# A change to a kernel

A Trainium2 kernel in Tile for eight cores. Each change is traced through the code before it is run; then its result is given, and at the end why.

## The reference

~~~python
import numpy as np
import jax
import jax.numpy as jnp
def _softmax(x, axis=-1):
    return jax.nn.softmax(x, axis=axis)
def _gelu(x):
    return jax.nn.gelu(x, approximate=True)
def _silu(x):
    return jax.nn.silu(x)
def _sigmoid(x):
    return jax.nn.sigmoid(x)
def _layernorm(x, axis=-1, eps=1e-05):
    m = jnp.mean(x, axis=axis, keepdims=True)
    v = jnp.var(x, axis=axis, keepdims=True)
    return (x - m) / jnp.sqrt(v + eps)
def _scatter_add(tgt, idx, src, axis=0):
    return tgt.at[idx].add(src)
def _segment_sum(src, seg, n):
    return jax.ops.segment_sum(src, seg, n)
kernel_name = 'mk_prb_d1_jaxref_r4_4f3c0f'
def setup_float32(seed: int=0):
    np.random.seed(seed)
    _w = jnp.asarray
    def _L0_attn_setup():
        import jax, jax.numpy as jnp
        import numpy as np
        N_HEADS = 16
        MAX_DIST = 64
        key = jax.random.key(0)
        ks = jax.random.split(key, 7)
        B, S, D = (16, 128, 256)
        hd = D // N_HEADS
        num_rel = 2 * MAX_DIST + 1
        s = 0.02
        return {'x': jax.random.normal(ks[0], (B, S, D), dtype=jnp.float32), 'Wq': jax.random.normal(ks[1], (D, D), dtype=jnp.float32) * s, 'Wk': jax.random.normal(ks[2], (D, D), dtype=jnp.float32) * s, 'Wv': jax.random.normal(ks[3], (D, D), dtype=jnp.float32) * s, 'Eq': jax.random.normal(ks[4], (num_rel, hd), dtype=jnp.float32) * s, 'Ek': jax.random.normal(ks[5], (num_rel, hd), dtype=jnp.float32) * s, 'Ev': jax.random.normal(ks[6], (num_rel, hd), dtype=jnp.float32) * s}
    _L0_attn_in = _L0_attn_setup()
    def _L0_ffn_setup():
        import jax, jax.numpy as jnp
        import numpy as np
        NUM_EXPERTS = 8
        NUM_SELECTED = 2
        EXPERT_CAPACITY = 128
        NUM_GROUPS = 8
        def _routing(xg, w_router):
            G, T, H = xg.shape
            logits = jnp.einsum('gth,he->gte', xg, w_router)
            probs = jax.nn.softmax(logits, axis=-1)
            _gate, idx = jax.lax.top_k(probs, NUM_SELECTED)
            idx_kt = jnp.swapaxes(idx, 1, 2).reshape(G, -1)
            expert_mask = jax.nn.one_hot(idx_kt, NUM_EXPERTS, dtype=jnp.int32)
            priority = jnp.cumsum(expert_mask, axis=1) * expert_mask - 1
            priority = priority.reshape(G, NUM_SELECTED, T, NUM_EXPERTS)
            priority = jnp.swapaxes(priority, 1, 2).max(axis=2)
            dispatch = jax.nn.one_hot(priority, EXPERT_CAPACITY, dtype=xg.dtype)
            combine = probs[..., None] * dispatch
            return (dispatch, combine)
        key = jax.random.key(0)
        k1, k2, k3, k4 = jax.random.split(key, 4)
        B, S, H, F = (8, 512, 256, 1024)
        return {'x': jax.random.normal(k1, (B, S, H), jnp.float32), 'w_router': jax.random.normal(k2, (H, NUM_EXPERTS), jnp.float32) * 0.02, 'wi': jax.random.normal(k3, (NUM_EXPERTS, H, F), jnp.float32) * 0.02, 'wo': jax.random.normal(k4, (NUM_EXPERTS, F, H), jnp.float32) * 0.02}
    _L0_ffn_in = _L0_ffn_setup()
    _d = {'L0_attn_x': _L0_attn_in['x'], 'L0_attn_Wq': _L0_attn_in['Wq'], 'L0_attn_Wk': _L0_attn_in['Wk'], 'L0_attn_Wv': _L0_attn_in['Wv'], 'L0_attn_Eq': _L0_attn_in['Eq'], 'L0_attn_Ek': _L0_attn_in['Ek'], 'L0_attn_Ev': _L0_attn_in['Ev'], 'L0_ffn_w_router': _L0_ffn_in['w_router'], 'L0_ffn_wi': _L0_ffn_in['wi'], 'L0_ffn_wo': _L0_ffn_in['wo']}
    _x0 = _d['L0_attn_x']
    _d['L0_attn_x'] = jax.random.normal(jax.random.fold_in(jax.random.key(0), 1), (8, 1024, 256), dtype=_x0.dtype)
    del _x0
    return _d
def reference_float32(L0_attn_x, L0_attn_Wq, L0_attn_Wk, L0_attn_Wv, L0_attn_Eq, L0_attn_Ek, L0_attn_Ev, L0_ffn_w_router, L0_ffn_wi, L0_ffn_wo):
    def _L0_attn_ref(x, Wq, Wk, Wv, Eq, Ek, Ev):
        import jax, jax.numpy as jnp
        import numpy as np
        N_HEADS = 16
        MAX_DIST = 64
        B, S, D = x.shape
        H = N_HEADS
        hd = D // H
        r = jnp.arange(S)
        rel = jnp.clip(r[:, None] - r[None, :], -MAX_DIST, MAX_DIST) + MAX_DIST
        def proj(W):
            return jnp.einsum('bsd,de->bse', x, W).reshape(B, S, H, hd).transpose(0, 2, 1, 3)
        q, k, v = (proj(Wq), proj(Wk), proj(Wv))
        a_q = Eq[rel]
        a_k = Ek[rel]
        a_v = Ev[rel]
        content = jnp.einsum('bhld,bhmd->bhlm', q, k)
        rel_k = jnp.einsum('bhld,lmd->bhlm', q, a_k)
        rel_q = jnp.einsum('bhmd,lmd->bhlm', k, a_q)
        pos_pos = jnp.einsum('lmd,lmd->lm', a_q, a_k)
        scale = 1.0 / hd ** 0.5
        logits = (content + rel_k + rel_q + pos_pos) * scale
        attn = jax.nn.softmax(logits, axis=-1)
        out = jnp.einsum('bhlm,bhmd->bhld', attn, v) + jnp.einsum('bhlm,lmd->bhld', attn, a_v)
        return out.transpose(0, 2, 1, 3).reshape(B, S, D)
    def _L0_ffn_ref(x, w_router, wi, wo):
        import jax, jax.numpy as jnp
        import numpy as np
        NUM_EXPERTS = 8
        NUM_SELECTED = 2
        EXPERT_CAPACITY = 128
        NUM_GROUPS = 8
        def _routing(xg, w_router):
            G, T, H = xg.shape
            logits = jnp.einsum('gth,he->gte', xg, w_router)
            probs = jax.nn.softmax(logits, axis=-1)
            _gate, idx = jax.lax.top_k(probs, NUM_SELECTED)
            idx_kt = jnp.swapaxes(idx, 1, 2).reshape(G, -1)
            expert_mask = jax.nn.one_hot(idx_kt, NUM_EXPERTS, dtype=jnp.int32)
            priority = jnp.cumsum(expert_mask, axis=1) * expert_mask - 1
            priority = priority.reshape(G, NUM_SELECTED, T, NUM_EXPERTS)
            priority = jnp.swapaxes(priority, 1, 2).max(axis=2)
            dispatch = jax.nn.one_hot(priority, EXPERT_CAPACITY, dtype=xg.dtype)
            combine = probs[..., None] * dispatch
            return (dispatch, combine)
        B, S, H = x.shape
        T = B * S // NUM_GROUPS
        xg = x.reshape(NUM_GROUPS, T, H)
        dispatch, combine = _routing(xg, w_router)
        expert_in = jnp.einsum('gth,gtec->gech', xg, dispatch)
        h = jax.nn.gelu(jnp.einsum('gech,ehf->gecf', expert_in, wi))
        expert_out = jnp.einsum('gecf,efh->gech', h, wo)
        out = jnp.einsum('gech,gtec->gth', expert_out, combine)
        return out.reshape(B, S, H)
    x = L0_attn_x
    xn = _layernorm(x, axis=-1)
    x = x + _L0_attn_ref(xn, L0_attn_Wq, L0_attn_Wk, L0_attn_Wv, L0_attn_Eq, L0_attn_Ek, L0_attn_Ev) + _L0_ffn_ref(xn, L0_ffn_w_router, L0_ffn_wi, L0_ffn_wo)
    return x
_drawn_inputs = setup_float32
def setup_float32(seed=0):
    import zlib
    import numpy as np
    out = dict(_drawn_inputs(seed))
    spreads = {}
    factors = {'L0_attn_Wq': 8.0,
     'L0_attn_Wk': 8.0,
     'L0_attn_Wv': 5.299,
     'L0_attn_Eq': 8.0,
     'L0_attn_Ek': 8.0,
     'L0_attn_Ev': 3.396,
     'L0_ffn_w_router': 2.834,
     'L0_ffn_wi': 2.693}
    for name, (base, spread) in spreads.items():
        noise = np.random.default_rng([zlib.crc32(name.encode()), seed]).standard_normal(out[name].shape)
        drawn = base * np.exp(spread * noise) if base else spread * noise
        out[name] = jnp.asarray(drawn.astype(out[name].dtype))
    for name, factor in factors.items():
        out[name] = (out[name] * factor).astype(out[name].dtype)
    return out
def setup_inputs():
    return {k: jnp.asarray(v).astype(jnp.bfloat16) for k, v in setup_float32(0).items()}
def reference(**inputs):
    out = reference_float32(**{k: v.astype(jnp.float32) for k, v in inputs.items()})
    return jax.tree.map(lambda v: v.astype(jnp.bfloat16), out)
~~~

## The kernel

This version passes the check below. Parts that the changes do not touch are left out, as marked.

~~~python
import concourse.bass as bass
from concourse import mybir
# ... lines 3 to 8 stand in the diff
RW = 32 * 192 + 64
def input_shard_spec():
    return {"L0_attn_x": (("core_a", "core_b", "hbm"), None, None)}
def kernel(tc, ins, outs):
    from contextlib import ExitStack
    nc = tc.nc
    V, S, G, PE = nc.vector, nc.scalar, nc.gpsimd, nc.tensor
    x_d = ins["L0_attn_x"]
    out = outs[0]
    def mm(o, lhsT, rhs, start=True, stop=True):
# ... lines 19 to 24 stand in the diff
        base = es.enter_context(tc.sbuf_pool(name="base", bufs=1))
        lgp = es.enter_context(tc.psum_pool(name="lgp", bufs=2))
        pop = es.enter_context(tc.psum_pool(name="pop", bufs=1))
        msp = es.enter_context(tc.psum_pool(name="msp", bufs=3))
        def bank(name="mb"):
            return msp.tile([128, 512], F32, name=name, tag="mb")
        mo = ExitStack()
        mpool = mo.enter_context(tc.sbuf_pool(name="mpool", bufs=1, side="right"))
        eo_ = ExitStack()
        early = eo_.enter_context(tc.sbuf_pool(name="early", bufs=1, side="right"))
        xt = base.tile([128, 8, 256], BF, name="xt")
        xv = x_d[0].rearrange("(t p) d -> p t d", p=128)
        for c in range(4):
            nc.sync.dma_start(out=xt[:, 2 * c:2 * c + 2, :], in_=xv[:, 2 * c:2 * c + 2, :])
        Er, Eb = {}, {}
        for nm in ("q", "k", "v"):
            d = ins["L0_attn_E" + nm]
            Er[nm] = early.tile([128, 16], BF, name="Er" + nm)
            nc.scalar.dma_start(out=Er[nm][:], in_=d[0:128, :])
            Eb[nm] = early.tile([128, 2, 16], BF, name="Eb" + nm)
            nc.scalar.dma_start(out=Eb[nm][:, 0, :], in_=d[0:1, :].partition_broadcast(128))
            nc.scalar.dma_start(out=Eb[nm][:, 1, :], in_=d[128:129, :].partition_broadcast(128))
        Er1q = early.tile([128, 16], BF, name="Er1q")
        nc.scalar.dma_start(out=Er1q[:], in_=ins["L0_attn_Eq"][1:129, :])
        Wraw = {}
        for nm in ("q", "k", "v"):
            Wraw[nm] = early.tile([128, 2, 256], BF, name="W" + nm)
            nc.sync.dma_start(out=Wraw[nm][:], in_=ins["L0_attn_W" + nm][:, :].rearrange("(k p) e -> p k e", p=128))
        wr = early.tile([128, 2, 8], BF, name="wr")
        nc.sync.dma_start(out=wr[:], in_=ins["L0_ffn_w_router"][:, :].rearrange("(k p) e -> p k e", p=128))
        ident = base.tile([128, 128], BF, name="ident")
        identL = base.tile([128, 128], BF, name="identL")
        identR = base.tile([128, 128], BF, name="identR")
# ... lines 58 to 64 stand in the diff
                        base=0, channel_multiplier=1)
        G.affine_select(out=anti[:], in_=ones[:], pattern=[[1, 128]], compare_op=ALU.is_equal, fill=0.0,
                        base=-127, channel_multiplier=1)
        G.memset(mneg["q"][:], -1.0)
        G.memset(mneg["k"][:], -1.0)
        G.affine_select(out=mneg["q"][:], in_=mneg["q"][:], pattern=[[1, 128]], compare_op=ALU.is_ge, fill=0.0,
                        base=-127, channel_multiplier=1)
        G.affine_select(out=mneg["k"][0:64], in_=mneg["k"][0:64], pattern=[[1, 128]], compare_op=ALU.is_ge, fill=0.0,
                        base=-63, channel_multiplier=1)
        G.affine_select(out=mneg["k"][64:128], in_=mneg["k"][64:128], pattern=[[1, 128]], compare_op=ALU.is_ge,
# ... lines 75 to 81 stand in the diff
        V.tensor_copy(identR[64:128, 64:128], ident[64:128, 64:128])
        pidx = base.tile([128, 1], I32, name="pidx")
        pmod = base.tile([128, 1], I32, name="pmod")
        rowc = base.tile([128, 2], F32, name="rowc")
        G.iota(pidx[:], pattern=[[0, 1]], base=0, channel_multiplier=1)
        V.tensor_single_scalar(pmod[:], pidx[:], 31, op=ALU.bitwise_and)
        V.tensor_scalar(rowc[:, 0:1], pmod[:], 17.0, None, op0=ALU.is_equal)
        V.tensor_scalar(rowc[:, 1:2], pmod[:], 16.0, None, op0=ALU.is_equal)
        A = {nm: base.tile([128, 4, 1024], BF, name="A" + nm) for nm in ("q0", "q1", "k0", "k1")}
        Vt = [base.tile([128, 8, 288], BF, name=f"V{i}") for i in range(2)]
        EVT = base.tile([128, 256, 16], BF, name="EVT")
        EVC = base.tile([128, 64, 2, 16], BF, name="EVC")
        OT = base.tile([128, 4, 1024], BF, name="OT")
# ... lines 95 to 109 stand in the diff
            V.memset(s_[:, 64:].rearrange("p (n c) -> p n c", c=192)[:, :, 128:192], 0.0)
        for i in range(2):
            V.memset(Vt[i][:], 1.0)
        st = early.tile([128, 8, 6], F32, name="st")
        mv = early.tile([128, 8, 2], F32, name="mv")
        rstd = early.tile([128, 8], F32, name="rstd")
        nmr = early.tile([128, 8], F32, name="nmr")
        epst = early.tile([128, 1], F32, name="epst")
        V.memset(epst[:], 1e-5)
        for t in range(8):
            V.bn_stats(st[:, t, :], xt[:, t, :])
# ... lines 121 to 123 left out
        V.scalar_tensor_tensor(nmr[:], mv[:, :, 0], -1.0, rstd[:], op0=ALU.mult, op1=ALU.mult)
        xh = mpool.tile([128, 8, 256], BF, name="xh")
        xhT = early.tile([128, 2, 1024], BF, name="xhT")
        xlT = early.tile([128, 2, 1024], BF, name="xlT")
        Wp = {}
        for nm in ("q", "k"):
            Wp[nm] = early.tile([128, 2, 16, 32], BF, name="Wp" + nm)
            G.memset(Wp[nm][:], 0.0)
            for k in range(2):
                G.tensor_copy(Wp[nm][:, k, :, 0:16], Wraw[nm][:, k, :].rearrange("p (h d) -> p h d", d=16))
        Dd = {}
        for nm in ("q", "k", "v"):
            Dd[nm] = early.tile([128, 2, 16], BF, name="D" + nm)
            for i in range(2):
                V.tensor_tensor(Dd[nm][:, i, :], Er[nm][:], Eb[nm][:, i, :], op=ALU.subtract)
        Dq1 = early.tile([128, 16], BF, name="Dq1")
        V.tensor_tensor(Dq1[:], Er1q[:], Eb["q"][:, 0, :], op=ALU.subtract)
        ppt = early.tile([128, 2, 16], F32, name="ppt")
# ... lines 142 to 154 left out
        for n, (tab, mov) in enumerate(((TK, anti), (TQ, ident))):
            tp = bank("tp")
# ... lines 157 to 172 left out
        for hf in range(2):
            for k in range(2):
                tp = bank("tp")
# ... lines 176 to 179 left out
        def proj(g):
            for a, nm in enumerate(("k", "q")):
                b0 = 2 if nm == "k" else 0
                for hf in range(2):
                    pj = bank("pj")
                    for k in range(2):
                        mm(pj[:], Wp[nm][:, k, 4 * g:4 * g + 4, :], xhT[:, k, hf * 512:(hf + 1) * 512], k == 0, k == 1)
                    for i in range(2):
                        dst = A[nm + str(i)][:, g, hf * 512:(hf + 1) * 512]
                        bv = bvec[:, b0 + i:b0 + i + 1]
                        if i == 0:
                            S.activation(dst, pj[:], ACTF.Identity, bias=bv)
                        else:
                            V.tensor_scalar(dst, pj[:], bv, None, op0=ALU.add)
        proj(0)
        for t in range(8):
            pj = bank("pj")
            for k in range(2):
                mm(pj[:, 0:256], xhT[:, k, t * 128:(t + 1) * 128], Wraw["v"][:, k, :], k == 0, k == 1)
            for i in range(2):
                V.tensor_tensor(Vt[i][:, t, 0:272].rearrange("p (h d) -> p h d", d=17)[:, :, 0:16],
                                pj[:, 0:256].rearrange("p (h d) -> p h d", d=16),
                                Eb["v"][:, i:i + 1, :].to_broadcast([128, 16, 16]), op=ALU.add)
        def ev_tables():
            zt = early.tile([128, 16], BF, name="zt")
# ... lines 205 to 209 left out
            G.memset(EVC[:], 0.0)
            for i, sc in enumerate((scr0[:, :], scr1[:, :])):
                er = early.tile([128, 128, 16], BF, name="er")
                nc.sync.dma_start(out=er[:], in_=bass.AP(tensor=sc.tensor, offset=sc.offset + 16,
                                                         ap=[[16, 128], [16, 128], [1, 16]]))
                for c4 in range(4):
                    tp = bank("tp")
                    mm(tp[:], anti[:], er[:, c4 * 32:c4 * 32 + 32, :])
                    S.copy(EVT[:, i * 128 + c4 * 32:i * 128 + c4 * 32 + 32, :],
# ... lines 219 to 226 stand in the diff
                for tt in range(2):
                    t = t2 * 2 + tt
                    xf = early.tile([128, 256], F32, name="xf", bufs=2)
                    xl = early.tile([128, 256], BF, name="xl", bufs=2)
                    G.tensor_scalar(xf[:], xt[:, t, :], mv[:, t, 0:1], rstd[:, t:t + 1],
                                    op0=ALU.subtract, op1=ALU.mult)
                    G.tensor_tensor(xl[:], xf[:], xh[:, t, :], op=ALU.subtract)
                    for k in range(2):
                        mm(tp[:, k * 256 + tt * 128:k * 256 + (tt + 1) * 128], xl[:, k * 128:(k + 1) * 128], ident[:])
                V.tensor_copy(xlT[:, :, t2 * 256:(t2 + 1) * 256], tp[:].rearrange("p (k l) -> p k l", k=2))
            lgs = early.tile([128, 8, 8], F32, name="lgs")
            m8 = early.tile([128, 8, 8], F32, name="m8")
            rp = bank("rp")
            for t in range(8):
                for n, (src, k) in enumerate(((xhT, 0), (xhT, 1), (xlT, 0), (xlT, 1))):
                    mm(rp[:, t * 8:t * 8 + 8], src[:, k, t * 128:(t + 1) * 128], wr[:, k, :], n == 0, n == 3)
            V.tensor_copy(lgs[:], rp[:, 0:64].rearrange("p (t e) -> p t e", e=8))
            for t in range(8):
                V.max(m8[:, t, :], lgs[:, t, :])
            mk = early.tile([128, 2, 8, 8], BF, name="mk")
            for kk in range(2):
                V.tensor_tensor(mk[:, kk], lgs[:], m8[:, :, kk:kk + 1].to_broadcast([128, 8, 8]), op=ALU.is_equal)
            pr = early.tile([128, 8, 8], F32, name="pr")
            ssum = early.tile([128, 8], F32, name="ssum")
            V.tensor_tensor(pr[:], lgs[:], m8[:, :, 0:1].to_broadcast([128, 8, 8]), op=ALU.subtract)
# ... lines 252 to 268 stand in the diff
            nc.sync.dma_start(out=w[:], in_=ins["L0_ffn_wi"][e].rearrange("(k p) f -> p k f", p=128))
            wts["i", e] = w
        def load_wo(e):
            w = wpool.tile([128, 8, 256], BF, name="wo")
# ... lines 273 to 304 stand in the diff
                        for ff in range(4):
                            f = hf * 4 + ff
                            for k in range(2):
                                mm(hp[:, ff * 128:(ff + 1) * 128], wi[:, k, f * 128:(f + 1) * 128], ein[:, k, :],
# ... lines 309 to 332 stand in the diff
                    for jp in range(2):
                        stg = stgs[stn[0] % 3]
                        stn[0] += 1
                        for th in range(2):
                            kb = [bank("kb") for _ in range(2)]
                            for tt in range(4):
                                T = th * 4 + tt
                                for jj in range(2):
                                    rows = slice(32 * (2 * jp + jj), 32 * (2 * jp + jj) + 32)
                                    mm(kb[jj][:, tt * 128:(tt + 1) * 128], src[rows, g, 128 * T:128 * T + 128], tab[rows, :])
                            for jj in range(2):
                                for tt in range(4):
                                    n = 64 + (jj * 8 + th * 4 + tt) * 192
                                    c = 127
                                    V.scalar_tensor_tensor(stg[:, n:n + 128], mneg[s][:],
                                                           kb[jj][:, tt * 128 + c:tt * 128 + c + 1],
                                                           kb[jj][:, tt * 128:tt * 128 + 128], op0=ALU.mult, op1=ALU.add)
                            yield
                        d = skw[g, s]
                        if jp == 0:
# ... lines 353 to 360 stand in the diff
            return bass.AP(tensor=a.tensor, offset=off, ap=[[RW - 1, 64], [8 * 192, nj], [192, nT], [1, n]])
        bsel = {}
        def load_b(hf, g):
            i = (hf * 4 + g) % NB
            bsel[hf, g] = (bqs[i], bks[i])
            for s, b in (("q", bqs[i]), ("k", bks[i])):
                d = skw[g, s]
                for h in range(2):
                    ps = slice(64 * h, 64 * h + 64)
                    nc.sync.dma_start(out=b[ps, :, 64 * h:64 * h + 768].rearrange("p j (t c) -> p j t c", c=192),
                                      in_=skew(d, 64 * h, 0, 4, 4 * hf, 4, 64 * h, 192))
                if s == "q" and hf == 0:
                    nc.sync.dma_start(out=b[0:64, :, 768:832], in_=skew(d, 0, 0, 4, 4, 1, 0, 64)[:, :, 0])
                if s == "q" and hf == 1:
                    nc.sync.dma_start(out=b[64:128, :, 0:64], in_=skew(d, 64, 0, 4, 3, 1, 192, 64)[:, :, 0])
        PW = {}
        def step(g, hf, T, po, first, last):
            lo = hf * 512
            dl = 128 * T
            Tl = T - 4 * hf
            P = pp_.tile([128, 4, 512], BF, name="P")
            bd = min(max(dl + 64, lo), lo + 512)
            pieces = [(i, a, b) for i, a, b in ((0, lo, bd), (1, bd, lo + 512)) if b > a]
            diag = 0 <= Tl < 4
            left = T > 0 and 1 <= Tl <= 4
            right = T < 7 and -1 <= Tl <= 2
            if diag or left or right:
                bq, bk = bsel[hf, g]
            for pair in range(2):
                lg = lgp.tile([128, 2, 512], F32, name="lg", tag="lg")
                js = [(jj, pair * 2 + jj) for jj in range(2)]
                for jj, j in js:
                    rows = slice(32 * j, 32 * j + 32)
                    for n, (i, a, b) in enumerate(pieces):
                        mm(lg[:, jj, a - lo:b - lo], A[f"k{i}"][rows, g, dl:dl + 128], A[f"q{i}"][rows, g, a:b], n == 0, False)
                for jj, j in js:
                    if diag:
                        o = lg[:, jj, dl - lo:dl - lo + 128]
                        mm(o, ident[:], bq[:, j, 192 * Tl + 64:192 * Tl + 192], False, False)
                        mm(o, bk[:, j, 192 * Tl + 64:192 * Tl + 192], ident[:], False, True)
                    if left:
                        mm(lg[:, jj, dl - 64 - lo:dl - lo], identL[:], bq[:, j, 192 * Tl:192 * Tl + 64], False, False)
                    if right:
                        mm(lg[:, jj, dl + 128 - lo:dl + 192 - lo], identR[:], bq[:, j, 192 * Tl + 192:192 * Tl + 256], False, False)
                for jj, j in js:
                    if left:
                        mm(lg[0:64, jj, dl - 64 - lo:dl - lo], bk[:, j, 192 * Tl:192 * Tl + 64], ident[:, 64:128], False, True)
                    if right:
                        mm(lg[64:128, jj, dl + 128 - lo:dl + 192 - lo], bk[:, j, 192 * Tl + 192:192 * Tl + 256],
# ... lines 410 to 435 stand in the diff
            pd = PW["d"][:].rearrange("p l t g j -> p l (t g j)")
            pc = PW["c"][:].rearrange("p l t g j -> p l (t g j)")
            for b in range(4):
                rb = bank("rb")
                rv4 = rb[0:64, :].rearrange("p (h i d) -> p h i d", h=2, i=16)
                for i in range(16):
                    mm(rv4[:, :, i, :], pc[:, b * 16 + i, :], EVC[:, b * 16 + i, :, :], i == 0, False)
                for h in range(2):
                    for i in range(16):
                        pl = h * 64 + b * 16 + i
                        mm(rv4[:, h, i, :], pd[:, pl, :], EVT[:, 64 + pl, :], False, h == 1 and i == 15)
# ... lines 447 to 449 left out
            for dh in range(2):
                tb = bank("tb")
                for d8 in range(8):
                    mm(tb[:, d8 * 64:(d8 + 1) * 64], RV[:, (dh * 8 + d8) // 4, (d8 % 4) * 128:(d8 % 4) * 128 + 128], ident[0:64, 0:64])
                V.tensor_copy(RVT[:, :, dh * 8:dh * 8 + 8], tb[:].rearrange("p (d x) -> p x d", d=8))
            return RVT
        def finalize(hf, RVT, mine, fin):
            for tl in range(4):
                t = hf * 4 + tl
                tp = bank("tp")
                for g in range(4):
                    mm(tp[:, g * 128:(g + 1) * 128], OT[:, g, t * 128:(t + 1) * 128], ident[:])
                tv = tp[:].rearrange("p (h d) -> p h d", d=32)
                rc = fin.tile([128, 16, 1], F32, name="rc", bufs=2)
                nm_ = fin.tile([128, 16, 16], F32, name="nm_", bufs=2)
                V.reciprocal(rc[:], tv[:, :, 16:17])
                V.tensor_tensor(nm_[:], tv[:, :, 0:16], RVT[:, tl * 16:(tl + 1) * 16, :], op=ALU.add)
                V.tensor_tensor(nm_[:], nm_[:], rc[:].to_broadcast([128, 16, 16]), op=ALU.mult)
                V.tensor_tensor(mine[:, tl, :], nm_[:].rearrange("p h d -> p (h d)"), xt[:, t, :], op=ALU.add)
        def send(hf, mine, every):
# ... lines 470 to 475 left out
            for r in range(8):
                (nc.sync if r % 2 == 0 else nc.scalar).dma_start(
                    out=out[r, hf * 512:(hf + 1) * 512].rearrange("(t p) d -> p t d", p=128), in_=every[:, r])
        def chain(*gens):
            for gen in gens:
                yield from gen
        def advance(gen, n):
            for _ in range(n):
                if next(gen, "end") == "end":
# ... lines 485 to 526 stand in the diff
                    fin2 = es.enter_context(tc.sbuf_pool(name="fin2", bufs=1, side="right"))
                    mines = [fin2.tile([128, 4, 256], BF, name=f"mine{h}") for h in range(2)]
# ... lines 529 to 536 stand in the diff
~~~

## The check

Each version is built for the chip and then run in the instruction-level simulator with its race detector on. The run must end, and the outputs must be finite and agree with the reference within bounds. A version can fail by a data race, a semaphore race, a deadlock, NaN or inf, wrong values, a read of memory that it has not written, or a refusal by the build. The simulator fills memory that was never written with NaN and refuses most reads of bytes that still belong to an earlier tile. Tile gives a tile its slot at its first write; tiles of one tag take their slots in the order in which the code first writes them, while other ready work may be reordered; a deadlock over slots is found when the kernel is built.

## Change 1, to the kernel above

~~~diff
--- before.py
+++ after.py
@@ -3,6 +3,7 @@
 BF = mybir.dt.bfloat16
 F32 = mybir.dt.float32
 I32 = mybir.dt.int32
+U32 = mybir.dt.uint32
 ALU = mybir.AluOpType
 ACTF = mybir.ActivationFunctionType
 AX = mybir.AxisListType
@@ -19,6 +20,8 @@
         return PE.matmul(o, lhsT=lhsT, rhs=rhs, start=start, stop=stop, skip_group_check=True)
     scr0 = nc.dram_tensor("scr0", [256, 16], BF, kind="Internal")
     scr1 = nc.dram_tensor("scr1", [256, 16], BF, kind="Internal")
+    xbuf = nc.dram_tensor("xbuf", [1024, 256], BF, kind="Internal")
+    ebuf = nc.dram_tensor("ebuf", [1024, 256], BF, kind="Internal")
     skw = {(g, s): nc.dram_tensor(f"skw{g}{s}", [128, RW], BF, kind="Internal") for g in range(4) for s in "qk"}
     es = ExitStack()
     with es:
@@ -58,7 +61,7 @@
         ones = base.tile([128, 128], BF, name="ones")
         triu = base.tile([128, 128], BF, name="triu")
         anti = base.tile([128, 128], BF, name="anti")
-        iota_c = base.tile([128, 128], BF, name="iota_c")
+        iota_e = base.tile([128, 8], F32, name="iota_e")
         mneg = {s: base.tile([128, 128], BF, name="mneg" + s) for s in "qk"}
         V.memset(ones[:], 1.0)
         G.affine_select(out=ident[:], in_=ones[:], pattern=[[-1, 128]], compare_op=ALU.is_equal, fill=0.0,
@@ -75,7 +78,7 @@
                         fill=0.0, base=-127, channel_multiplier=1)
         G.affine_select(out=triu[:], in_=ones[:], pattern=[[1, 128]], compare_op=ALU.is_ge, fill=0.0,
                         base=0, channel_multiplier=-1)
-        G.iota(iota_c[:], pattern=[[1, 128]], base=0, channel_multiplier=0, allow_small_or_imprecise_dtypes=True)
+        G.iota(iota_e[:], pattern=[[128, 8]], base=0, channel_multiplier=0, allow_small_or_imprecise_dtypes=True)
         V.memset(identL[:], 0.0)
         V.memset(identR[:], 0.0)
         V.tensor_copy(identL[0:64, 0:64], ident[0:64, 0:64])
@@ -95,15 +98,14 @@
         OTp = base.tile([128, 4, 1024], BF, name="OTp")
         TK = base.tile([128, 128], BF, name="TK")
         TQ = base.tile([128, 128], BF, name="TQ")
-        NB = 3
+        NB = 2
         bqs = [base.tile([128, 4, 832], BF, name=f"bq{i}") for i in range(NB)]
         bks = [base.tile([128, 4, 832], BF, name=f"bk{i}") for i in range(NB)]
         for b in bks:
             V.memset(b[64:128, :, 0:64], 0.0)
             V.memset(b[0:64, :, 768:832], 0.0)
         pp_ = es.enter_context(tc.sbuf_pool(name="pp_", bufs=3))
-        st_ = ExitStack()
-        stp = st_.enter_context(tc.sbuf_pool(name="stp", bufs=1))
+        stp = es.enter_context(tc.sbuf_pool(name="stp", bufs=1))
         stgs = [stp.tile([128, 64 + 16 * 192], BF, name=f"stg{i}") for i in range(3)]
         for s_ in stgs:
             V.memset(s_[:, 0:64], 0.0)
@@ -219,8 +221,11 @@
                            tp[:].rearrange("p (c d) -> p c d", d=16))
             G.tensor_copy(EVC[64:128, :, 0, :], EVT[64:128, 192:256, :])
             G.tensor_copy(EVC[0:64, :, 1, :], EVT[0:64, 0:64, :])
-        slot = mpool.tile([128, 8, 8], F32, name="slot")
-        prb = mpool.tile([128, 8, 8], BF, name="prb")
+        idx = mpool.tile([128, 2, 8], U32, name="idx")
+        pk = mpool.tile([128, 2, 8], F32, name="pk")
+        zx = mpool.tile([128, 256], BF, name="zx")
+        V.memset(zx[:], 0.0)
+        nc.sync.dma_start(out=xbuf[:, :].rearrange("(p n) d -> p n d", n=8), in_=zx[:].unsqueeze(1).to_broadcast([128, 8, 256]))
         def router():
             for t2 in range(4):
                 tp = bank("tp")
@@ -252,17 +257,28 @@
             S.activation(pr[:], pr[:], ACTF.Exp)
             V.reduce_sum(ssum[:], pr[:], axis=AX.X)
             V.reciprocal(ssum[:], ssum[:])
-            V.tensor_tensor(prb[:], pr[:], ssum[:].unsqueeze(2).to_broadcast([128, 8, 8]), op=ALU.mult)
+            V.tensor_tensor(pr[:], pr[:], ssum[:].unsqueeze(2).to_broadcast([128, 8, 8]), op=ALU.mult)
             cp = bank("cp")
             mkf = mk[:].rearrange("p k t e -> p (k t) e")
             mm(cp[:, 0:128], triu[:], mk[:].rearrange("p k t e -> p (k t e)"), True, False)
             for s in range(15):
                 mm(cp[:, (s + 1) * 8:128], ones[:], mkf[:, s:s + 1, :].to_broadcast([128, 15 - s, 8]), False, s == 14)
-            cm = early.tile([128, 2, 64], F32, name="cm")
-            V.tensor_tensor(cm[:], cp[:, 0:128].rearrange("p (k f) -> p k f", k=2),
-                            mk[:].rearrange("p k t e -> p k (t e)"), op=ALU.mult)
-            V.scalar_tensor_tensor(slot[:].rearrange("p t e -> p (t e)"), cm[:, 0, :], -1.0, cm[:, 1, :],
-                                   op0=ALU.add, op1=ALU.add)
+            cm = early.tile([128, 3, 2, 8, 8], F32, name="cm")
+            rd = early.tile([128, 3, 2, 8], F32, name="rd")
+            V.tensor_tensor(cm[:, 0], cp[:, 0:128].rearrange("p (k t e) -> p k t e", k=2, t=8), mk[:], op=ALU.mult)
+            for kk in range(2):
+                V.tensor_tensor(cm[:, 1, kk], mk[:, kk], iota_e[:].unsqueeze(1).to_broadcast([128, 8, 8]), op=ALU.mult)
+                V.tensor_tensor(cm[:, 2, kk], mk[:, kk], pr[:], op=ALU.mult)
+            V.reduce_sum(rd[:].rearrange("p a k t -> p (a k t)"), cm[:].rearrange("p a k t e -> p (a k t) e"), axis=AX.X)
+            V.tensor_copy(pk[:], rd[:, 2])
+            ovf = early.tile([128, 2, 8], F32, name="ovf")
+            V.tensor_scalar(ovf[:], rd[:, 0], 128.5, 4096.0, op0=ALU.is_gt, op1=ALU.mult)
+            V.scalar_tensor_tensor(ovf[:], rd[:, 0], -1.0, ovf[:], op0=ALU.add, op1=ALU.add)
+            V.tensor_tensor(idx[:], ovf[:], rd[:, 1], op=ALU.add)
+            for kk in range(2):
+                for t in range(8):
+                    G.indirect_dma_start(out=xbuf[:, :], out_offset=bass.IndirectOffsetOnAxis(ap=idx[:, kk, t:t + 1], axis=0),
+                                         in_=xh[:, t, :], in_offset=None, bounds_check=1023, oob_is_err=False)
         wts = {}
         def load_wi(e):
             w = wpool.tile([128, 2, 1024], BF, name="wi")
@@ -273,32 +289,22 @@
             nc.sync.dma_start(out=w[:], in_=ins["L0_ffn_wo"][e].rearrange("(k p) f -> p k f", p=128))
             wts["o", e] = w
         def moe():
-            DT = mpool2.tile([128, 8, 1024], BF, name="DT")
-            eo = mpool2.tile([128, 8, 256], BF, name="eo")
             hst = mpool2.tile([128, 4, 8, 128], BF, name="hst")
-            sprs = mpool2.tile([128, 8], F32, name="sprs")
+            gth = mpool2.tile([128, 8, 2, 256], BF, name="gth")
+            G.memset(gth[:], 0.0)
+            load_wi(0)
             for eb in range(2):
                 for e in range(4 * eb, 4 * eb + 4):
-                    load_wi(e)
-                    De = wpool.tile([128, 8, 128], BF, name="De")
-                    for t in range(8):
-                        G.tensor_scalar(De[:, t, :], iota_c[:], slot[:, t, e:e + 1], None, op0=ALU.is_equal)
+                    if e % 4 < 3:
+                        load_wi(e + 1)
+                    xs = wpool.tile([128, 256], BF, name="xs")
+                    nc.sync.dma_start(out=xs[:], in_=xbuf[e * 128:(e + 1) * 128, :])
                     gp = bank("gp")
                     for k in range(2):
-                        for t in range(8):
-                            mm(gp[:, k * 128:(k + 1) * 128], xh[:, t, k * 128:(k + 1) * 128], De[:, t, :], t == 0, t == 7)
-                    for t in range(8):
-                        mm(gp[:, 256:257], De[:, t, :], prb[:, t, e:e + 1], t == 0, t == 7)
+                        mm(gp[:, k * 128:(k + 1) * 128], xs[:, k * 128:(k + 1) * 128], ident[:])
                     ein = wpool.tile([128, 2, 128], BF, name="ein")
                     V.tensor_copy(ein[:], gp[:, 0:256].rearrange("p (k c) -> p k c", k=2))
-                    V.tensor_copy(sprs[:, e:e + 1], gp[:, 256:257])
                     yield
-                    for hf in range(2):
-                        tp = bank("tp")
-                        for tt in range(4):
-                            mm(tp[:, tt * 128:(tt + 1) * 128], De[:, hf * 4 + tt, :], ident[:])
-                        V.tensor_copy(DT[:, e, hf * 512:(hf + 1) * 512], tp[:])
-                        yield
                     wi = wts["i", e]
                     for hf in range(2):
                         hp = bank("hp")
@@ -309,24 +315,34 @@
                                    k == 0, k == 1)
                         V.tensor_copy(hst[:, e % 4, hf * 4:hf * 4 + 4, :], hp[:].rearrange("p (f c) -> p f c", f=4))
                         yield
+                load_wo(4 * eb)
                 for e2 in range(4):
                     S.activation(hst[:, e2], hst[:, e2], ACTF.Gelu_apprx_tanh)
+                if eb == 0:
+                    load_wi(4)
                 for e in range(4 * eb, 4 * eb + 4):
-                    load_wo(e)
+                    if e % 4 < 3:
+                        load_wo(e + 1)
                     ep = bank("ep")
                     for f in range(8):
                         mm(ep[:, 0:256], hst[:, e % 4, f, :], wts["o", e][:, f, :], f == 0, f == 7)
-                    V.tensor_scalar(eo[:, e, :], ep[:, 0:256], sprs[:, e:e + 1], None, op0=ALU.mult)
+                    eo = wpool.tile([128, 256], BF, name="eo")
+                    V.tensor_copy(eo[:], ep[:, 0:256])
+                    nc.sync.dma_start(out=ebuf[e * 128:(e + 1) * 128, :], in_=eo[:])
                     yield
             for t in range(8):
-                fp = bank("fp")
-                for e in range(8):
-                    mm(fp[:, 0:256], DT[:, e, t * 128:(t + 1) * 128], eo[:, e, :], e == 0, e == 7)
-                V.tensor_tensor(xt[:, t, :], fp[:, 0:256], xt[:, t, :], op=ALU.add)
-                yield
+                for kk in range(2):
+                    G.indirect_dma_start(out=gth[:, t, kk, :], out_offset=None, in_=ebuf[:, :],
+                                         in_offset=bass.IndirectOffsetOnAxis(ap=idx[:, kk, t:t + 1], axis=0),
+                                         bounds_check=1023, oob_is_err=False)
+            for t in range(8):
+                tm = wpool.tile([128, 256], F32, name="tm")
+                V.scalar_tensor_tensor(tm[:], gth[:, t, 0, :], pk[:, 0, t:t + 1], xt[:, t, :], op0=ALU.mult, op1=ALU.add)
+                V.scalar_tensor_tensor(xt[:, t, :], gth[:, t, 1, :], pk[:, 1, t:t + 1], tm[:], op0=ALU.mult, op1=ALU.add)
+            yield
         stn = [0]
-        def tables():
-            for g in range(4):
+        def tables(g):
+            if True:
                 for s in "qk":
                     src = A["k0"] if s == "q" else A["q0"]
                     tab = TQ if s == "q" else TK
@@ -353,8 +369,6 @@
                             nc.sync.dma_start(out=d[:, 0:64 + 16 * 192], in_=stg[:])
                         else:
                             nc.sync.dma_start(out=d[:, 64 + 16 * 192:RW], in_=stg[:, 64:])
-                if g < NB:
-                    load_b(0, g)
         def skew(d, p0, j0, nj, T0, nT, d0, n):
             a = d[:, :]
             off = a.offset + p0 * (RW - 1) + 63 + (j0 * 8 + T0) * 192 + d0
@@ -410,26 +424,39 @@
                            ident[:, 0:64], False, True)
                 S.activation(P[:, pair * 2:pair * 2 + 2, :], lg[:], ACTF.Exp, scale=0.25)
             if diag:
-                G.tensor_copy(PW["d"][:, :, Tl, g, :].rearrange("p l j -> p j l"), P[:, :, dl - lo:dl - lo + 128])
+                G.tensor_copy(PW["d"][:, :, Tl, g, :], P[:, :, dl - lo:dl - lo + 128].rearrange("p j l -> p l j"))
             if left:
-                G.tensor_copy(PW["c"][0:64, :, Tl - 1, g, :].rearrange("p l j -> p j l"), P[0:64, :, dl - 64 - lo:dl - lo])
+                with tc.high_priority():
+                    V.tensor_copy(PW["c"][0:64, :, Tl - 1, g, :], P[0:64, :, dl - 64 - lo:dl - lo].rearrange("p j l -> p l j"))
             if right:
-                G.tensor_copy(PW["c"][64:128, :, Tl + 1, g, :].rearrange("p l j -> p j l"), P[64:128, :, dl + 128 - lo:dl + 192 - lo])
-            for j in range(4):
-                h = 4 * g + j
-                for pi, (i, a, b) in enumerate(pieces):
-                    mm(po[32 * j:32 * j + 32, a - lo:b - lo], Vt[i][:, T, h * 17:h * 17 + 32],
-                       P[:, j, a - lo:b - lo], first and pi == 0, last)
+                with tc.high_priority():
+                    V.tensor_copy(PW["c"][64:128, :, Tl + 1, g, :], P[64:128, :, dl + 128 - lo:dl + 192 - lo].rearrange("p j l -> p l j"))
+            def pv():
+                for j in range(4):
+                    h = 4 * g + j
+                    for pi, (i, a, b) in enumerate(pieces):
+                        mm(po[32 * j:32 * j + 32, a - lo:b - lo], Vt[i][:, T, h * 17:h * 17 + 32],
+                           P[:, j, a - lo:b - lo], first and pi == 0, last)
+            return pv
+        pend = []
+        def flush():
+            while pend:
+                pend.pop(0)()
         def run(hf, g, Ts, partial):
             po = pop.tile([128, 512], F32, name="po")
+            lo = hf * 512
             for n, T in enumerate(Ts):
-                step(g, hf, T, po, n == 0, n == len(Ts) - 1)
+                pv = step(g, hf, T, po, n == 0, n == len(Ts) - 1)
+                flush()
+                pend.append(pv)
                 yield
-            lo = hf * 512
-            if partial:
-                V.tensor_copy(OTp[:, g, lo:lo + 512], po[:])
-            else:
-                V.tensor_tensor(OT[:, g, lo:lo + 512], po[:], OTp[:, g, lo:lo + 512], op=ALU.add)
+            def evac():
+                with tc.high_priority():
+                    if partial:
+                        V.tensor_copy(OTp[:, g, lo:lo + 512], po[:])
+                    else:
+                        V.tensor_tensor(OT[:, g, lo:lo + 512], po[:], OTp[:, g, lo:lo + 512], op=ALU.add)
+            pend.append(evac)
         def rel_v(hf, rvp):
             RV = OTp[0:64, :, hf * 512:hf * 512 + 512]
             RVT = rvp.tile([128, 64, 16], BF, name="RVT")
@@ -485,42 +512,61 @@
                     return False
             return True
         ev_tables()
-        A_ = [run(hf, g, (5, 6, 7) if hf == 0 else (0, 1, 2), True) for g in range(4) for hf in range(2)]
-        tg = tables()
-        advance(tg, 8)
-        n = 0
-        for g in range(4):
-            if g < 3:
-                proj(g + 1)
-            for n, _ in enumerate(chain(A_[2 * g], A_[2 * g + 1])):
-                advance(tg, 2 if n < 2 else 1)
-            if g == 2:
-                router()
-        while advance(tg, 1):
-            pass
-        st_.close()
+        pw_ = es.enter_context(tc.sbuf_pool(name="pw_", bufs=1))
+        fin = pw_
+        PW.update({"d": pw_.tile([128, 128, 4, 4, 4], BF, name="PWd"), "c": pw_.tile([128, 64, 4, 4, 4], BF, name="PWc")})
+        G.memset(PW["c"][64:128, :, 0], 0.0)
+        def A_(g):
+            return chain(run(0, g, (5, 6, 7), True), run(1, g, (0, 1, 2), True))
+        def B_(hf, g):
+            return run(hf, g, (4, 3, 2, 1, 0) if hf == 0 else (3, 4, 5, 6, 7), False)
+        def drain(gen):
+            while advance(gen, 1):
+                pass
+        tg = [tables(g) for g in range(4)]
+        proj(1)
+        advance(tg[0], 3)
+        for _ in A_(0):
+            advance(tg[0], 1)
+        drain(tg[0])
+        load_b(0, 0)
+        proj(2)
+        proj(3)
+        for n, _ in enumerate(A_(1)):
+            advance(tg[1], 2 if n < 2 else 1)
+        drain(tg[1])
+        load_b(0, 1)
+        router()
+        for _ in B_(0, 0):
+            advance(tg[2], 1)
+        for _ in A_(2):
+            advance(tg[2], 1)
+        drain(tg[2])
+        load_b(0, 2)
         eo_.close()
         mpool2 = mo.enter_context(tc.sbuf_pool(name="mpool2", bufs=1, side="right", reuse_waits="tile"))
         wpool = mo.enter_context(tc.sbuf_pool(name="wpool", bufs=2, side="right", reuse_waits="tile"))
-        pw_ = es.enter_context(tc.sbuf_pool(name="pw_", bufs=1))
-        PW.update({"d": pw_.tile([128, 128, 4, 4, 4], BF, name="PWd"), "c": pw_.tile([128, 64, 4, 4, 4], BF, name="PWc")})
-        G.memset(PW["c"][64:128, :, 0], 0.0)
         mg = moe()
-        fin = es.enter_context(tc.sbuf_pool(name="fin", bufs=1, side="left"))
-        for g in range(4):
-            for _ in run(0, g, (4, 3, 2, 1, 0), False):
-                advance(mg, 2)
-            if g + NB < 4:
-                load_b(0, g + NB)
-            elif g + NB < 8:
-                load_b(1, g + NB - 4)
+        for _ in B_(0, 1):
+            advance(tg[3], 2)
+        drain(tg[3])
+        for _ in A_(3):
+            advance(mg, 1)
+        load_b(0, 3)
+        for _ in B_(0, 2):
+            advance(mg, 1)
+        load_b(1, 0)
+        for _ in B_(0, 3):
+            advance(mg, 1)
+        load_b(1, 1)
+        flush()
         RVT = rel_v(0, fin)
         G.memset(PW["c"][64:128, :, 0], 0.0)
         G.memset(PW["c"][0:64, :, 3], 0.0)
         for g in range(4):
-            for n, _ in enumerate(run(1, g, (3, 4, 5, 6, 7), False)):
-                advance(mg, 2)
-                if g == 2 and n == 0:
+            for n, _ in enumerate(B_(1, g)):
+                advance(mg, 1)
+                if g == 3 and n == 0:
                     while advance(mg, 1):
                         pass
                     mo.close()
@@ -529,8 +575,9 @@
                     everys = [fin2.tile([128, 8, 4, 256], BF, name=f"every{h}") for h in range(2)]
                     finalize(0, RVT, mines[0], fin2)
                     send(0, mines[0], everys[0])
-            if g + NB < 4:
-                load_b(1, g + NB)
+            if g < 2:
+                load_b(1, g + 2)
+        flush()
         RVT = rel_v(1, fin)
         finalize(1, RVT, mines[1], fin2)
         send(1, mines[1], everys[1])
~~~

### Trace

1. The diff, hunk by hunk.
- `U32`; DRAM tensors `xbuf` and `ebuf`, [1024, 256] BF each.
- `iota_c` [128,128] BF becomes `iota_e` [128,8] F32, pattern `[[128, 8]]`.
- `NB` 3 to 2 (`bqs`, `bks`); `stp` now lives in `es`.
- `slot`, `prb` become `idx`, `pk`, `zx`; `xbuf` is zero-filled by DMA.
- Router: `pr` normalised in place; `cm`, `rd`, `ovf`, `idx`; 16 indirect scatters.
- `moe`: loads `xs`, no `De` or `DT`; prefetched `wi`/`wo`; `eo` stored to `ebuf`; 16 gathers into `gth`; two multiply-adds into `xt`.
- `tables(g)` split per g; `load_b` moved out of it.
- `step`: PW copies re-viewed, `c` copies moved to VectorE, `pv` and `evac` deferred through `pend`.
- Main schedule reordered; `pw_` opens early, `fin = pw_`.
- Last: `load_b(1, g + 2)` for g < 2, and a final `flush()`.

2. Slot arithmetic. The reference counts assignments k-major, then by token, and keeps positions 0..127. The unchanged `triu` matmul gives an inclusive count inside each 128-token tile, and the `ones` matmuls add each earlier (k, t) block. `cm[:, 0]` keeps the chosen expert's count, so `rd[:, 0]` is 1-based. `cm[:, 1]` yields 128·e, since `iota_e` is 0, 128, ..., 896. Count 1, expert 3: ovf = 0 + (1-1), idx = 384. Count 128, expert 7: 127 + 896 = 1023. Count 129: 4096 + 128 + 128e, above `bounds_check=1023`, so the row is skipped. With 2048 assignments for 1024 slots some are certain to be skipped. All values are exact in fp32, and two kept assignments never share a row, so the Trainium skill's DMA page rule on unique scatter indices within one DMA holds.

3. Are the new vector operands sound? `cm` has 3·2·8·8 elements; merged it is [128, 48, 8], reduced to `rd` as [128, 48]. `pk` takes `rd[:, 2]`, the chosen probability, after `pr` has been normalised. `cp` is the only PSUM input of its instruction. The conversion to `idx` is of nonnegative whole numbers. These close.

4. Who writes `xbuf` before `xs` reads it? `zx` is memset, then the DMA with view `(p n) d` covers 128·8 = 1024 rows. The scatters name `xbuf[:, :]` whole, so they overlap both the zero fill and each `xs` read; the dependencies come from those accesses. Slots of an expert with fewer than 128 tokens hold zero. Same for `ebuf`: rows e·128..e·128+127 for e = 0..7 are stored before any gather is emitted, and each gather names the whole tensor.

5. Can a skipped gather leave NaN in `gth`? An out-of-range row is not transferred, leaving old bytes. `G.memset(gth[:], 0.0)` covers all [8, 2, 256] elements first, so a dropped assignment contributes pk·0. This closes the 0·NaN suspicion.

6. Expert layout. `mm(gp[:, k*128...], xs[:, k...], ident)` gives xsᵀ, d on partitions and slot on columns, the layout `ein[:, k, :]` needs. Two starts in one bank clear bits only, and nothing accumulates afterwards. `ep` is slot by 256; it is stored unweighted and weighted later by `pk`. The old code scaled by the slot's probability at `eo`, so the result is the same. The two last instructions for t give pk0·g0 + xt, then pk1·g1 + tm, into `xt`. The router's read of raw `xt` for `xf` precedes them.

7. Can the weight prefetch starve a tag with two slots? `wi`: 0 and 1 are loaded, then 2 at e=1, after the matmuls on 0 are emitted; 3 at e=2. `load_wi(4)` follows all uses of 2, and 5 at e=4 follows 3. `wo`: 0, 1, then 2 at e=1 after 0's use; 3 after 1; 4 at eb=1 after 2. Every needed slot has its last reader earlier in the code. Each `bank` use in `moe` is copied out before its yield, and `tables` holds two of three banks only within one advance.

8. `po` has one bank and its evacuation is deferred. At run end `pend` = [pv_last, evac]. The next run calls `tile`, then `step`, whose writes go to `lg`, `P` and `PW`, then `flush()` emits pv_last and evac, and only then is the new `pv` appended. Its first write to the new `po` comes after the old evac. No cycle. A pending `pv` keeps one `P` of three alive, and the next step takes another. Closures capture the locals of their own call.

9. Does any OTp or OT consumer precede a deferred evac? A_(0)'s second evac is flushed in A_(1)'s first step. B_(0,0)'s evac reads `OTp[:, 0, 0:512]`, written at A_(0). A_(3) precedes B_(0,3). `flush()` stands before `rel_v(0)`, which reuses the OTp half, and another before `rel_v(1)`. Closed.

10. `bqs` with two slots. (0,0) slot 0, (0,1) slot 1; (0,2) slot 0 after B_(0,0); (0,3) slot 1 after B_(0,1); (1,0) slot 0 after B_(0,2); (1,1) slot 1 after B_(0,3); (1,2) and (1,3) after B_(1,0) and B_(1,1). Each comes before its use and after the previous user's. Each hf=0 load follows a `drain` of that g, so all RW columns in `skw` are stored. Tables yield 2·2·2 = 8: g=0 gets 3+5, g=1 gets 2+2+1+1+1+1 = 8, g=2 gets up to 11, g=3 gets up to 10. `proj` of each g comes first. The unwritten corner `bq[64:128, :, 0:64]` at hf=0 would be read only by Tl=-1 or a left at Tl=0; hf=0 has left at Tl≥1 (columns from 192), so it is untouched.

11. PW. `out` [128,128,4] matches P's `p j l -> p l j`. For hf=0, `c[0:64]` gets indices 0..3 from T=1..4, `c[64:128]` gets 1..3 from T=0..2, and index 0 is memset. For hf=1, T=3..6 fill 0..3 above, T=5..7 fill 0..2 below, and index 3 is memset. A_ runs have Tl ≥ 5 or ≤ -2 and write none. The hf=1 writes follow `rel_v(0)` in the code, so they are ordered behind its reads.

12. Space, with `stp` and `pw_` alive together. Printed base: 103984 B. `pp_` 12288, `stp` 3·3136·2 = 18816, `pw_` 16384+8192 plus RVT 2048 = 26624. Left: 161712. While `early` lives, the right side is `mpool` 4736 plus about 26.5 KB: near 193 KB. Later: `mpool` 4736, `mpool2` 16384, `wpool` 2·10752 = 21504, so 204336. With `fin2` about 39 KB: near 200.8 KB. The Trainium skill's SBUF page gives about 208 KiB, 212992 B, usable. The old version came to about 211100 B on the same count, so the peak falls. Some small tiles are in omitted lines; over 19 KB of unseen `early` tiles would be needed to break the first phase.

13. Pool lifetimes. All `early` readers (`proj` 1..3, `router`) are emitted before `eo_.close()`, and no pending closure touches `early`. `xh`, `idx` and `pk` are in `mpool`, open until `mo.close()`. `moe` yields 33 times; 31 advances precede g=3, and the g=3, n=0 loop ends it before the close. `finalize(0)` reads `xt` afterwards and RVT before `rel_v(1)` rewrites it.

14. Weighing. No step ended in a fault. The riskiest new access is the indirect scatter and gather through `xbuf` and `ebuf`; it is closed by the whole-tensor operands `xbuf[:, :]` and `ebuf[:, :]`, the zero fill, and `G.memset(gth[:], 0.0)`. The next risk is the deferred evacuation of the single `po` bank, closed by `flush()` preceding `pend.append(pv)`. The forecast is a pass, with residual doubt over how the indirect DMAs are tracked and over unprinted tile sizes.

Verdict before the run: it passes the check (chance of passing: 80 in 100).

### Result

The version passed the check.

## Why change 1 passed

A near version produced NaN or inf:

~~~text
concourse.bass_interp.WorkerFailure: Worker process crashed during simulation: 1 (exit code 1), 2 (exit code 1), 3 (exit code 1), 4 (exit code 1), 5 (exit code 1), 6 (exit code 1), 7 (exit code 1), 8 (exit code 1)
Worker 1 raised bass_rust.NonfiniteError: skw0k has 96224 nan elements, 48.94205729166667%
(The other workers' errors are in this exception's `raised`, and on stderr.)
~~~

From that version to this one:

~~~diff
--- before.py
+++ after.py
@@ -342,6 +342,6 @@
             yield
         stn = [0]
-        def tables():
-            for g in range(4):
+        def tables(g):
+            if True:
                 for s in "qk":
                     src = A["k0"] if s == "q" else A["q0"]
@@ -521,20 +521,26 @@
         def B_(hf, g):
             return run(hf, g, (4, 3, 2, 1, 0) if hf == 0 else (3, 4, 5, 6, 7), False)
-        tg = tables()
+        def drain(gen):
+            while advance(gen, 1):
+                pass
+        tg = [tables(g) for g in range(4)]
         proj(1)
-        advance(tg, 2)
+        advance(tg[0], 3)
         for _ in A_(0):
-            advance(tg, 1)
+            advance(tg[0], 1)
+        drain(tg[0])
         load_b(0, 0)
         proj(2)
         proj(3)
         for n, _ in enumerate(A_(1)):
-            advance(tg, 2 if n < 2 else 1)
+            advance(tg[1], 2 if n < 2 else 1)
+        drain(tg[1])
         load_b(0, 1)
         router()
         for _ in B_(0, 0):
-            advance(tg, 1)
+            advance(tg[2], 1)
         for _ in A_(2):
-            advance(tg, 1)
+            advance(tg[2], 1)
+        drain(tg[2])
         load_b(0, 2)
         eo_.close()
@@ -543,7 +549,6 @@
         mg = moe()
         for _ in B_(0, 1):
-            advance(tg, 2)
-        while advance(tg, 1):
-            pass
+            advance(tg[3], 2)
+        drain(tg[3])
         for _ in A_(3):
             advance(mg, 1)
~~~

The easiest place to break was `load_b(0, g)` reading a half-filled `skw` tensor. In `tables`, the `yield` stands before the store of each `stg`, so eight yields per g leave the last store (`s == "k"`, `jp == 1`) for a ninth resume. Here `advance(tg[0], 3)` plus six steps of `A_(0)` gives nine calls. For g = 1 the calls are exactly eight, so `drain(tg[1])` alone emits that store before `load_b(0, 1)`. Tile orders a read behind writes already emitted; a later write cannot supply it. This rule follows from the code and the message.

The near version called `advance(tg, 2)` and then six more: eight in all. `load_b(0, 0)` was emitted while columns 3136 to 6207 of `skw0k` had no store. The message fits the h = 0 load exactly. It reads 64·4·768 = 196608 elements. Heads 2 and 3 are 98304 of them, less 2080 (the sum of p + 1 over 64 rows, because the skew reaches back into stored columns): 96224, or 48.942%. The load for g = 1 would have come after 16 calls, again one short (not run).

On a chip. No chip run of this version is shown, and a pass in the simulator leaves that open.

The trace in hindsight. The forecast was right. Step 10 decided it with "Each hf=0 load follows a `drain` of that g". One count there is false: "g=0 gets 3+5". `A_(0)` yields six times, so the calls are 3+6 = 9: eight stop at yields and the ninth runs the last store. The step also counts eight for g = 1 without saying that eight leaves a store pending. The pass settles, for this simulator, the doubts of step 14 on tracking of the indirect DMAs and on space. Step 12 relied on tiles in left-out lines for its first phase.

To carry over. When a generator that yields before its store is interleaved with other work, count the resumes up to each consumer of that store; resumes equal to the yields leave the last store unissued unless the generator is drained first.
